# A change to a kernel

A Trainium2 kernel in raw Bass. Each change is traced through the code before it is run; then its result is given, and at the end why.

## The inputs

From the reference program:

~~~python
kernel_name = 'mk_xattn_ffn_d4_seqx_r8_5d6018'
~~~

The reference program's inputs, by name, type and shape:

~~~text
x: float32 [2, 512, 128]
ctx_768: float32 [2, 77, 96]
mask_BxS_bf1: bool [2, 512]
mask_BxS2_bf1: bool [2, 77]
mask_BxS2_bk0: bool [2, 77]
L0_xattn_Wq: float32 [128, 128]
L0_xattn_Wk: float32 [96, 128]
L0_xattn_Wv: float32 [96, 128]
L0_xattn_W_film_in: float32 [128, 256]
L0_xattn_b_film_in: float32 [256]
L0_xattn_W_film_out: float32 [128, 256]
L0_xattn_b_film_out: float32 [256]
L0_xattn_g_norm_in: float32 [128]
L0_xattn_b_norm_in: float32 [128]
L0_xattn_g_norm_out: float32 [128]
L0_xattn_b_norm_out: float32 [128]
L0_xattn_g_ffn: float32 [128]
L0_xattn_b_ffn: float32 [128]
L0_xattn_W1: float32 [128, 512]
L0_xattn_b1: float32 [512]
L0_xattn_W2: float32 [512, 128]
L0_xattn_b2: float32 [128]
L0_xattn_log_dt: float32 [128]
L0_xattn_A_re: float32 [128, 64]
L0_xattn_A_im: float32 [128, 64]
L0_xattn_C_re: float32 [128, 64]
L0_xattn_C_im: float32 [128, 64]
L0_xattn_D_skip: float32 [128]
L0_xattn_mod_gate: float32 []
L0_ffn_Wq: float32 [128, 1024]
L0_ffn_bq: float32 [1024]
L0_ffn_Wk: float32 [128, 1024]
L0_ffn_bk: float32 [1024]
L0_ffn_Wv: float32 [128, 1024]
L0_ffn_bv: float32 [1024]
L0_ffn_Wr: float32 [128, 16]
L0_ffn_br: float32 [16]
L0_ffn_Wo: float32 [256, 128]
L0_ffn_bo: float32 [128]
L1_xattn_Wq: float32 [128, 128]
L1_xattn_Wk: float32 [128, 96]
L1_xattn_Wv: float32 [128, 96]
L1_xattn_Wo: float32 [128, 128]
L1_ffn_signatures_raw: float32 [64, 128]
L1_ffn_knot_values: float32 [8]
L1_ffn_temperature: float32 [1]
L1_ffn_compress_w1: float32 [128, 32]
L1_ffn_compress_b1: float32 [32]
L1_ffn_compress_w2: float32 [32, 2]
L1_ffn_compress_b2: float32 [2]
L1_ffn_spline_w1: float32 [64, 2, 16]
L1_ffn_spline_b1: float32 [64, 16]
L1_ffn_spline_w2: float32 [64, 16, 1]
L1_ffn_spline_b2: float32 [64, 1]
L1_ffn_directions: float32 [64, 128]
L1_ffn_norm_gamma: float32 [128]
L1_ffn_norm_beta: float32 [128]
L1_ffn_output_scale: float32 [1]
L2_xattn_ln_x_g: float32 [96]
L2_xattn_ln_x_b: float32 [96]
L2_xattn_ln_l_g: float32 [128]
L2_xattn_ln_l_b: float32 [128]
L2_xattn_qn_g: float32 [64]
L2_xattn_kn_g: float32 [64]
L2_xattn_Wq: float32 [128, 128]
L2_xattn_Wkv: float32 [256, 96]
L2_xattn_Wlkv: float32 [256, 128]
L2_xattn_Wo: float32 [128, 128]
L2_xattn_bo: float32 [128]
L2_ffn_router_w: float32 [8, 128]
L2_ffn_expert_bias: float32 [8]
L2_ffn_w1: float32 [8, 256, 128]
L2_ffn_w3: float32 [8, 256, 128]
L2_ffn_w2: float32 [8, 128, 256]
L2_ffn_sw1: float32 [2, 256, 128]
L2_ffn_sw3: float32 [2, 256, 128]
L2_ffn_sw2: float32 [2, 128, 256]
L3_xattn_Wq: float32 [128, 1024]
L3_xattn_Wk: float32 [96, 1024]
L3_xattn_Wv: float32 [96, 1024]
L3_xattn_Wo: float32 [1024, 128]
L3_xattn_bo: float32 [128]
L3_ffn_W_fc: float32 [512, 128]
L3_ffn_ln_w: float32 [512]
L3_ffn_ln_b: float32 [512]
L3_ffn_W_proj: float32 [128, 512]
~~~

## The kernel

This version passes the check below. Parts that the changes do not touch are left out, as marked.

~~~python
import numpy as np
import concourse.bass as bass
from concourse import mybir
from contextlib import ExitStack
F32 = mybir.dt.float32
U32 = mybir.dt.uint32
I32 = mybir.dt.int32
U8 = mybir.dt.uint8
ALU = mybir.AluOpType
ACT = mybir.ActivationFunctionType
AX = mybir.AxisListType
P = 128
NB, S, D = 2, 512, 128
NT = NB * S // P
TB = S // P
NC, DC = 77, 96
TOK = NB * S
# ... lines 18 to 24 left out
NE, NSH, HE = 8, 2, 256
H3, D3 = 16, 64
# ... lines 27 to 57 left out
def program(nc, A, out):
    ctx = ExitStack()
    with ctx:
# ... lines 61 to 64 left out
        bank = [ctx.enter_context(nc.psum_tensor(f"bank{i}", [P, 512], F32)) for i in range(8)]
        arenaA, arenaB = sb("arenaA", P, 12288), sb("arenaB", P, 14592)
        def part(region, at, *shape):
            n = int(np.prod(shape))
            v = region[:, at:at + n]
            if len(shape) == 1:
                return v
            names = "abcd"[:len(shape)]
            return v.rearrange(f"p ({' '.join(names)}) -> p {' '.join(names)}", **dict(zip(names, shape)))
# ... lines 74 to 91 left out
        X = sb("X", P, NT, D)
        xn = sb("xn", P, NT, D)
        xnT = sb("xnT", P, TOK)
# ... lines 95 to 108 left out
        ln_moments, ln_rstd, ln_done = sem("ln_moments"), sem("ln_rstd"), sem("ln_done")
        ln_turned, ln_T = sem("ln_turned"), sem("ln_T")
# ... lines 111 to 129 left out
            def link(self, ins):
                self.n += 1
                ins.then_inc(self.s, 1)
                self.eng.wait_ge(self.s, self.n)
        def bc(col, *shape):
            while len(col.shape) < len(shape):
                col = col.unsqueeze(len(col.shape))
            return col.broadcast_to(list(shape))
# ... lines 138 to 145 left out
        def vec_moments(st, src, which=range(NB)):
            for b in which:
                for t in range(b * TB, (b + 1) * TB):
                    ins = nc.vector.bn_stats(stats[:, t, :], src[:, t, :])
                st.link(ins)
                vec_aggregate(b)
# ... lines 152 to 161 left out
        def vec_normalise(dve, i, src, dst, which=range(NB)):
            for b in which:
                dve.wait_ge(ln_rstd, NB * i + b + 1)
                for t in range(b * TB, (b + 1) * TB):
                    nc.vector.tensor_scalar(dst[:, t, :], src[:, t, :], mv[:, t, 0:1], rstd[:, t:t + 1],
                                            ALU.subtract, ALU.mult).then_inc(ln_done, 1)
        def vec_normalise_add(dve, i, src, g, which):
            for b in which:
# ... lines 170 to 172 left out
                for t in r:
                    nc.vector.scalar_tensor_tensor(tmp[:, t, :], src[:, t, :], mv[:, t, 0:1], g, ALU.subtract, ALU.mult).then_inc(ln_done, 1)
                for t in r:
                    dve.wait_ge(ln_done, NT * LN_ADDED[i - 1] + t + 1)
# ... lines 177 to 181 left out
        def pool_add_row(pool, row, after):
            pool.wait_ge(ln_done, after)
            nc.gpsimd.tensor_tensor(X[:], X[:], bm(row, NT), ALU.add).then_inc(row_added, 1)
        def pe_turn(pe, done, before, src, which=range(NB), banks=(0, 1)):
            for t in range(which[0] * TB, (which[-1] + 1) * TB):
                pe.wait_ge(done, before + t + 1)
                ins = nc.tensor.transpose(bank[banks[t // TB]][:, (t % TB) * P:(t % TB + 1) * P], src[:, t, :], ident)
                if t % TB == TB - 1:
                    ins.then_inc(ln_turned, 1)
# ... lines 191 to 193 left out
        def act_turned(act, n, scale=None, bias=None, which=range(NB), banks=(0, 1)):
            for b in which:
                act.wait_ge(ln_turned, NB * n + b + 1)
                dst = xnT[:, b * S:(b + 1) * S]
                if scale is None:
                    ins = nc.scalar.copy(dst, bank[banks[b]][:])
                elif bias is None:
                    ins = nc.scalar.activation(dst, bank[banks[b]][:], ACT.Copy, scale=scale)
                else:
                    ins = nc.scalar.activation(dst, bank[banks[b]][:], ACT.Identity, scale=scale, bias=bias)
                ins.then_inc(ln_T, 1)
# ... lines 205 to 226 left out
        xt = sb("xt", P, NT, D)
# ... lines 228 to 299 left out
        def pe_scores0(pe):
            for t in range(NT):
                if t == 0:
                    pe.wait_ge(ctx0_copy, 2 + H0)
                if t % TB == 0:
                    pe.wait_ge(ln_T, t // TB + 1)
# ... lines 306 to 343 left out
        def vec_weight0(dve, st, g):
# ... lines 345 to 347 left out
            nc.vector.tensor_tensor(w0[:, r], w0[:, r], bc(tmask[:, r], P, 2, H0), ALU.mult).then_inc(w_ready, 1)
# ... lines 349 to 354 left out
        def act_sums0(act, g):
            act.wait_ge(top_ready, g + 1)
            act.wait_ge(e0_ready, 2 * g + 2)
            for t in GROUPS[g]:
                for h in range(H0):
                    ins = nc.scalar.activation(s0[:, t, h, 0:KEEP], top0[:, t, h, :], ACT.Exp, scale=SC0, bias=nb0[:, t, h:h + 1],
                                               accum_out=sum0[:, t, h:h + 1])
# ... lines 362 to 533 left out
        def act_s4_columns(act):
# ... lines 535 to 537 left out
            A_(hh4[:, :, 0:LA // 2], vH[:, :, LA // 2:0:-1], ACT.Sin, scale=V["lowturn"], bias=V["qturn"]).then_inc(s4_act, 1)
# ... lines 539 to 543 left out
        def act_s4_turns(act):
            A_ = nc.scalar.activation
            act.wait_ge(s4_vec, V_GC)
            A_(gg4[:], gg4[:], ACT.Sin, scale=-TURN, bias=V["qturn"]).then_inc(s4_act, 1)
            act.wait_ge(s4_vec, V_GS)
            A_(sG, sG, ACT.Sin, scale=-TURN, bias=V["oturn"]).then_inc(s4_act, 1)
# ... lines 550 to 587 left out
        def pe_dft_x(pe, b, chunks):
            pe.wait_ge(*loaded["dft"])
            for q4 in chunks:
                pe.wait_ge(xk_ready, b * TB + q4 + 1)
# ... lines 592 to 655 left out
        def pool_skip(pool, st, b):
# ... lines 657 to 662 left out
            tt(tmp[:, r], tmp[:, r], xn[:, r], ALU.add).then_inc(skip_ready, 1)
# ... lines 664 to 676 left out
        def pe_ffn0_up(pe, b):
# ... lines 678 to 681 left out
            pe.wait_ge(ln_T, NB * 1 + b + 1)
# ... lines 683 to 696 left out
        def act_ffn0(act):
            n = 0
            for b in range(NB):
                act_turned(act, 1, V["g_ffn"], V["b_ffn"], [b])
                for c in range(4):
                    act.wait_ge(ff_mm, n + 1)
                    nc.scalar.activation(hT0[:, c, b * S:(b + 1) * S], bank[4 + n % 4][:], ACT.Gelu,
                                         bias=V["b1"][:, c:c + 1]).then_inc(ff_gelu, 1)
# ... lines 705 to 749 left out
        def pe_route(pe):
            for b in range(NB):
                pe.wait_ge(ln_T, NB * 2 + b + 1)
                nc.tensor.matmul(bank[2 + b][0:HF, :], wr, xnT[:, b * S:(b + 1) * S], start=True, stop=True).then_inc(route_pe, 1)
# ... lines 754 to 793 left out
        def act_route(act):
            act.wait_ge(route_vec, 2)
            nc.scalar.activation(dt2[:], dt2[:], ACT.Exp, accum_out=gsum[:]).then_inc(rt_exp, 1)
# ... lines 797 to 807 left out
        def pe_qk0(pe, b):
            pe.wait_ge(heads_ready, b + 1)
            pe.wait_ge(heads_act, b + 1)
            for pair in range(2):
                for w in range(2):
# ... lines 813 to 817 left out
                    nc.tensor.matmul(bank[2 + n % 4][:], wsel[:, b, w, 2 * pair:2 * pair + 2, :].rearrange("p j c -> p (j c)"),
                                     xnT[:, b * S:(b + 1) * S], start=True, stop=True).then_inc(qk_mm, 1)
# ... lines 820 to 828 left out
        def act_qk0(act):
            n = 0
            for b in range(NB):
                for pair in range(2):
                    for w, (dst, sc) in enumerate(((qT, DF ** -0.5), (kT, 1.0))):
                        act.wait_ge(qk_mm, n + 1)
                        nc.scalar.activation(dst[:, b, pair, :], bank[2 + n % 4][:], ACT.Identity, scale=sc,
                                             bias=bsel[:, b, pair, w:w + 1]).then_inc(qk_ready, 1)
# ... lines 837 to 905 left out
        def vec_attend0(dve, st):
            Vv = nc.vector
            for n in range(NU + 4):
                if n < NU:
                    t, pair = n // 2, n % 2
                    for i in range(2):
                        h = 2 * pair + i
                        dve.wait_ge(sc_mm, 2 * n + i + 1)
                        Vv.tensor_reduce(nmax0[:, t, h:h + 1], bank[2 * (n % 2) + i][:], AX.X, ALU.max, negate=True).then_inc(sc_max, 1)
                m = n - 1
                if 0 <= m < NU:
                    t, hs = m // 2, slice(2 * (m % 2), 2 * (m % 2) + 2)
                    dve.wait_ge(sc_exp, 2 * (m + 1))
                    Vv.reciprocal(rinv0[:, t, hs], rsum0[:, t, hs]).then_inc(rinv_ready, 1)
# ... lines 920 to 949 left out
        def act_attend0(act):
            for n in range(NU + 2):
# ... lines 952 to 957 left out
                if n < NU:
# ... lines 959 to 961 left out
                    for i in range(2):
                        h = 2 * pair + i
                        act.wait_ge(sc_max, 2 * n + i + 1)
                        nc.scalar.activation(pb0[:, n % 2, i, :], bank[2 * (n % 2) + i][:], ACT.Exp, bias=nmax0[:, t, h:h + 1],
                                             accum_out=rsum0[:, t, h:h + 1]).then_inc(sc_exp, 1)
# ... lines 967 to 972 left out
        def pool_bias(pool, i, row, ready):
            pool.wait_ge(ln_done, NT * (i + 1))
# ... lines 975 to 1007 left out
        def pe_l1x(pe):
            for b in range(NB):
                pe_turn(pe, ln_done, NT * 4, xn, [b])
                pe_spin(6, 2)
                pe.wait_ge(ln_T, NB * 3 + b + 1)
# ... lines 1013 to 1041 left out
        def act_l1x(act):
# ... lines 1043 to 1048 left out
            for t in range(NT):
                nc.scalar.activation(e1[:, t, :], s1[:, t, :], ACT.Exp, scale=r1[:, t // TB:t // TB + 1], bias=mx1[:, t:t + 1],
                                     accum_out=rs1[:, t:t + 1]).then_inc(e1_ready, 1)
# ... lines 1052 to 1058 left out
        def vec_l1x(dve, st):
# ... lines 1060 to 1076 left out
            Vv.tensor_tensor(mx1[:].rearrange("p (b q) -> p b q", b=NB), mx1[:].rearrange("p (b q) -> p b q", b=NB),
                             bc(r1[:], P, NB, TB), ALU.mult).then_inc(l1x_vec, 1)
            for b, r in enumerate(halves()):
# ... lines 1080 to 1086 left out
                vec_moments(st, X, [b])
# ... lines 1088 to 1107 left out
        def vec_sigs(dve, st):
# ... lines 1109 to 1115 left out
            st.link(Vv.tensor_reduce(sig[:, 0:NCL], sg.rearrange("p (c j) -> p c j", c=NCL), AX.X, ALU.add))
# ... lines 1117 to 1120 left out
            Vv.reciprocal(rden[:], rden[:]).then_inc(sig_ready, 1)
        def pe_l1f(pe):
            pe.wait_ge(sig_ready, 1)
            for b in range(NB):
                pe.wait_ge(ln_T, NB * 4 + b + 1)
                for q4 in range(TB):
                    t = b * TB + q4
                    ins = nc.tensor.matmul(bank[2 + b][:, q4 * NG:(q4 + 1) * NG], xnT[:, t * P:(t + 1) * P], sig[:], start=True, stop=True)
                ins.then_inc(l1f_pe, 1)
            for b in range(NB):
                nc.tensor.matmul(bank[4 + b][0:CMP, :], V["cw1"], xnT[:, b * S:(b + 1) * S], start=True, stop=True).then_inc(l1f_pe, 1)
# ... lines 1132 to 1141 left out
            for b in range(NB):
                pe.wait_ge(l1f_vec, 4 + b)
                for q4 in range(TB):
                    ins = nc.tensor.transpose(bank[b][0:NTL, q4 * P:(q4 + 1) * P], oh1[:, b * TB + q4, :], ident)
# ... lines 1146 to 1156 left out
        def act_l1f(act):
            act.wait_ge(l1f_vec, 1)
            nc.scalar.activation(sg, sc1[:, :, 0:NCL], ACT.Exp, scale=-1.0).then_inc(l1f_act, 1)
            for b in range(NB):
                act.wait_ge(l1f_pe, b + 3)
                nc.scalar.activation(hT1[:, b * S:(b + 1) * S], bank[4 + b][0:CMP, :], ACT.Gelu, bias=V["cb1"][0:CMP]).then_inc(l1f_act, 1)
# ... lines 1163 to 1165 left out
            nc.scalar.activation(sg, cand, ACT.Exp, scale=-1.0).then_inc(l1f_act, 1)
# ... lines 1167 to 1176 left out
        def vec_gates(st):
# ... lines 1178 to 1181 left out
            L(Vv.reciprocal(fr, sg))
            L(Vv.tensor_scalar(fr, fr, float(KN - 1), None, ALU.mult))
            L(Vv.tensor_tensor(pick[:, :, :, 1:], fr.unsqueeze(3).broadcast_to([P, NT, TPC, KN - 2]), row(V["iota8"][:, 1:KN - 1]), ALU.is_ge))
            L(Vv.tensor_reduce(lo, pick[:, :, :, 1:], AX.X, ALU.add))
# ... lines 1186 to 1188 left out
            L(Vv.tensor_reduce(vl, held, AX.X, ALU.add))
            L(Vv.tensor_tensor(held, pick, row(kd[:]), ALU.mult))
            L(Vv.tensor_reduce(dv, held, AX.X, ALU.add))
            L(Vv.tensor_tensor(dv, fr, dv, ALU.mult))
            L(Vv.tensor_tensor(ga, vl, dv, ALU.add))
        def first_best(st, vals, best, onehot):
            Vv = nc.vector
            rev = bm(V["rev8"], NT)
            st.link(Vv.tensor_reduce(best[:], vals[:], AX.X, ALU.max))
            st.link(Vv.tensor_tensor(onehot[:], vals[:], bc(best[:], P, NT, 8), ALU.is_equal))
            st.link(Vv.tensor_tensor(onehot[:], onehot[:], rev, ALU.mult))
            st.link(Vv.tensor_reduce(best[:], onehot[:], AX.X, ALU.max))
            st.link(Vv.tensor_tensor(onehot[:], onehot[:], bc(best[:], P, NT, 8), ALU.is_equal))
        def vec_l1f(dve, st):
# ... lines 1203 to 1213 left out
            for t in range(NT):
                ins = Vv.tensor_tensor(oh1[:, t].rearrange("p (c j) -> p c j", c=NCL), sc1[:, t, NCL:NG].rearrange("p (c j) -> p c j", c=NCL),
                                       bc(ocl[:, t], P, NCL, TPC), ALU.mult)
            st.link(ins)
            Vv.tensor_reduce(cand, oh1[:].rearrange("p t (c j) -> p t j c", c=NCL), AX.X, ALU.add).then_inc(l1f_vec, 1)
# ... lines 1219 to 1221 left out
            for r in halves():
                for t in range(r.start, r.stop):
                    ins = Vv.tensor_tensor(oh1[:, t].rearrange("p (c j) -> p c j", c=NCL), bm(osl[:, t], NCL), bc(ocl[:, t], P, NCL, TPC), ALU.mult)
# ... lines 1225 to 1227 left out
            for b, r in enumerate(halves()):
                dve.wait_ge(l1f_act, 9 + 2 * b)
                h, x, g = hh1[:, r], hx1[:, r], got[:, r]
                Vv.tensor_tensor(h, g[:, :, 0:G_], bc(comp[:, r, 0], P, TB, G_), ALU.mult)
                st.link(Vv.tensor_tensor(x, g[:, :, G_:2 * G_], bc(comp[:, r, 1], P, TB, G_), ALU.mult))
# ... lines 1233 to 1235 left out
                st.link(Vv.tensor_reduce(mag[:, r], h, AX.X, ALU.add))
                st.link(Vv.tensor_tensor(mag[:, r], mag[:, r], g[:, :, 4 * G_], ALU.add))
                st.link(Vv.tensor_scalar(mag[:, r], mag[:, r], V["oscale"], None, ALU.mult))
                for t in range(r.start, r.stop):
                    ins = Vv.scalar_tensor_tensor(xt[:, t, :], got[:, t, 4 * G_ + 1:TABW], mag[:, t:t + 1], xn[:, t, :], ALU.mult, ALU.add)
                st.link(ins)
                vec_moments(st, xt, [b])
# ... lines 1243 to 1268 left out
        sc2 = [part(v[:].rearrange("p t d -> p (t d)"), 0, TB * H2, NC) for v in (xt, xn)]
# ... lines 1270 to 1315 left out
        def vec_c2_squares(dve, st):
            dve.wait_ge(c2_copy, 2)
            st.link(nc.vector.tensor_tensor(sqc[:], kvc[:, :, 0:D], kvc[:, :, 0:D], ALU.mult))
            nc.vector.tensor_reduce(ssc[:].rearrange("p b h -> p (b h)"), sqc[:].rearrange("p b (h c) -> p (b h) c", h=H2), AX.X, ALU.add).then_inc(c2_stats, 1)
# ... lines 1320 to 1324 left out
        def vec_c2_scale(dve):
            dve.wait_ge(c2_powers, 2)
            for b in range(NB):
                kk = kvc[:, b, 0:D].rearrange("p (h c) -> p h c", h=H2)
                ins = nc.vector.tensor_tensor(kk, kk, bc(ssc[:, b], NC, H2, D2), ALU.mult)
# ... lines 1330 to 1338 left out
        def vec_latents(dve):
            dve.wait_ge(twice_ready, 2)
            for t in range(NT):
                nc.vector.tensor_scalar(tmp2[:, t, :], X[:, t, :], mv[:, t, 0:1], mv2[:, t:t + 1], ALU.subtract, ALU.mult).then_inc(ln_done, 1)
        def pe_qkv2(pe):
            at = NB * DC
            for t in range(NT):
                if t % TB == 0:
                    pe.wait_ge(ln_T, NB * 5 + t // TB + 1)
                if t >= 4:
                    pe.wait_ge(qkv2_copy, t - 3)
                nc.tensor.matmul(bank[2 + t % 4][:, 0:3 * D], xnT[:, t * P:(t + 1) * P], packed["l2"][:, at:at + 3 * D],
# ... lines 1351 to 1354 left out
            for w in range(2):
                for b in range(NB):
                    pe.wait_ge(qk2_scaled, b + 1)
                    for q4 in range(TB):
                        ins = nc.tensor.transpose(bank[2 * w + b][:, q4 * P:(q4 + 1) * P], qkv2[:, b * TB + q4, w * D:(w + 1) * D], ident)
                    ins.then_inc(qk2_turned, 1)
        def act_qkv2(act):
# ... lines 1362 to 1366 left out
            for w, (dst, g) in enumerate(((qT2, qn2[:]), (kT2, V["kn"]))):
# ... lines 1368 to 1370 left out
        def vec_qkv2(dve, st):
            for b in range(NB):
# ... lines 1373 to 1375 left out
                nc.vector.tensor_reduce(ss2[:, r].rearrange("p t g -> p (t g)"), sq2[:, r].rearrange("p t (g c) -> p (t g) c", c=D2),
                                        AX.X, ALU.add).then_inc(ss2_ready, 1)
            for b in range(NB):
                r = range(b * TB, (b + 1) * TB)
                dve.wait_ge(inv2_ready, b + 2)
                for t in r:
                    v = qkv2[:, t, 0:2 * D].rearrange("p (g c) -> p g c", c=D2)
                    ins = nc.vector.tensor_tensor(v, v, bc(inv2[:, t], P, 2 * H2, D2), ALU.mult)
# ... lines 1384 to 1395 left out
        def pe_attend2(pe):
            pe.wait_ge(c2_copy, 3)
            for b in range(NB):
                pe.wait_ge(qkT2_ready, b + 1)
                for q4 in range(TB):
                    for h in range(H2):
                        r, t = slice(D2 * h, D2 * (h + 1)), b * TB + q4
                        ins = nc.tensor.matmul(bank[4 + b * H2 + h][:, q4 * NC:(q4 + 1) * NC], qT2[r, t * P:(t + 1) * P], kcT[r, b, :],
                                               start=True, stop=True)
                        if q4 == TB - 1:
                            ins.then_inc(c2_mm, 1)
            pe.wait_ge(qkT2_ready, 4)
            for n in range(NT + 3):
# ... lines 1409 to 1415 left out
                if n == NT + 1:
                    pe_turn(pe, ln_done, NT * 8, xn, [0])
# ... lines 1418 to 1459 left out
        def vec_attend2(dve, st):
# ... lines 1461 to 1467 left out
            for b in range(NB):
                ins = Vv.tensor_reduce(nmb[:, b].rearrange("p h q -> p (h q)"), sc2[b], AX.X, ALU.max, negate=True)
            st.link(ins)
            for n in range(NT + 4):
                if n < NT:
                    for h in range(H2):
                        dve.wait_ge(a2_mm, H2 * n + h + 1)
                        ins = Vv.tensor_reduce(nma[:, n, h:h + 1], score2(n, h)[:], AX.X, ALU.max, negate=True)
# ... lines 1476 to 1478 left out
                if 0 <= t < NT:
                    dve.wait_ge(a2_cexp, t + 1)
                    st.link(Vv.tensor_reduce(rsb[:, t], pc2[:, t % 2], AX.X, ALU.add))
                    st.link(Vv.tensor_tensor(rsa[:, t], rsa[:, t], rsb[:, t], ALU.add))
                    Vv.reciprocal(ri2[:, t], rsa[:, t]).then_inc(rinv_ready, 1)
# ... lines 1484 to 1502 left out
                if n == TB + 3:
                    dve.wait_ge(x2_added, TB)
                    vec_moments(st, X, [0])
# ... lines 1506 to 1508 left out
                if n == NT:
                    vec_normalise(dve, 8, X, xn, [0])
        def act_attend2(act):
            for n in range(NT + 2):
# ... lines 1513 to 1518 left out
                if n < NT:
# ... lines 1520 to 1522 left out
                    for h in range(H2):
                        nc.scalar.activation(pb2[:, n % 2, h, :], score2(n, h)[:], ACT.Exp, bias=nm2[:, n, h:h + 1],
                                             accum_out=rsa[:, n, h:h + 1]).then_inc(a2_exp, 1)
                    act.wait_ge(a2_shift, n + 1)
                    nc.scalar.activation(pc2[:, n % 2], pc2[:, n % 2], ACT.Exp).then_inc(a2_cexp, 1)
# ... lines 1528 to 1534 left out
                    nc.scalar.copy(pcT2[0:NC, t % 2, :], bank[5][0:NC, 0:H2 * P]).then_inc(pc2_act, 1)
        def pool_attend2(pool):
            for n in range(NT):
                pool.wait_ge(a2_max, n + 1)
                if n >= 2:
                    pool.wait_ge(a2_turned, 3 * (n - 1))
                nc.gpsimd.tensor_tensor(pc2[:, n % 2], ctx2(n), bc(nm2[:, n, :], P, H2, NC), ALU.add).then_inc(a2_shift, 1)
        NX = NE + NSH
        WE = 3 * HE
# ... lines 1544 to 1554 stand in the diff
                if n == 0:
                    pe.wait_ge(ln_T, NB * 6 + 1)
                    pe.wait_ge(*loaded["moe"])
                if n == 2:
                    pe_turn(pe, ln_done, NT * 8, xn, [1], TURN8)
                    pe.wait_ge(ln_T, NB * 6 + 2)
                if n == 4:
                    for t in range(NT):
# ... lines 1563 to 1585 stand in the diff
            for n in range(4 * NX):
                if n % 2 == 0 and n < 4:
                    act_turned(act, 6, which=[n // 2], banks=TURN8)
# ... lines 1589 to 1595 stand in the diff
        def vec_best_two(dve, st):
            Vv = nc.vector
            dve.wait_ge(lg_mm, 1)
            st.link(Vv.tensor_tensor(lg[:], bank[7][:, 0:NT * NE].rearrange("p (t e) -> p t e", e=NE), bm(V["ebias"], NT), ALU.add))
            for t in range(NT):
                ins = Vv.max(m8[:, t, :], lg[:, t, :])
            st.link(ins)
            Vv.tensor_tensor(e2x[:], m8[:, :, 1], m8[:, :, 0], ALU.subtract).then_inc(lg_diff, 1)
        def vec_best_places(st):
# ... lines 1605 to 1608 left out
        def vec_best_weights(dve, st):
# ... lines 1610 to 1612 left out
            st.link(Vv.reciprocal(wa[:], wb[:]))
            st.link(Vv.tensor_tensor(wb[:], e2x[:], wa[:], ALU.mult))
        def vec_combine(st):
            Vv = nc.vector
            for i, (dst, w) in enumerate(((cw, wa), (cwb, wb))):
                st.link(Vv.tensor_tensor(dst[:], bm(V["iota8"], NT), bc(ixf[:, :, i], P, NT, NE), ALU.is_equal))
                st.link(Vv.tensor_tensor(dst[:], dst[:], bc(w[:], P, NT, NE), ALU.mult))
            st.link(Vv.tensor_tensor(cw[:], cw[:], cwb[:], ALU.add))
        def vec_moe(dve, st):
# ... lines 1622 to 1646 stand in the diff
                    vec_best_two(dve, st)
                if n == 5:
                    vec_best_places(st)
                if n == 6:
# ... lines 1651 to 1659 stand in the diff
        vws = part(packed["dft"], 0, 2, 2, NB, D)
        HB3 = [(0, 6), (6, 11), (11, 16)]
        p3 = part(arenaB, 0, 3, H3, NC)
        pT3 = part(arenaB, 3 * HK3, 2, CK3, P)
        mx3, sm3 = part(arenaB, 6400, 3, H3), part(arenaB, 6448, 3, H3)
        kv3_mm, kv3_copy, f3_mm, f3_copy, vw3_out, vw3_in = sem("kv3_mm"), sem("kv3_copy"), sem("f3_mm"), sem("f3_copy"), [sem("vw3_out_even"), sem("vw3_out_odd")], sem("vw3_in")
        s3_mm, s3_max, s3_exp, s3_norm, s3_turned, pT3_act, pT3_dve, y3_mm, x3_added = (
            sem(n) for n in ("s3_mm", "s3_max", "s3_exp", "s3_norm", "s3_turned", "pT3_act", "pT3_dve", "y3_mm", "x3_added"))
        def pe_fold3(pe, first, last):
            for n in range(first, last + 1):
# ... lines 1670 to 1676 left out
                if c >= first:
# ... lines 1678 to 1682 left out
                    for i, r in enumerate(rows):
                        nc.tensor.matmul(bank[4 + i][:, 0:NB * NC], V["wqT3"][r, cc], k3[r, c % 2, :], start=True, stop=True).then_inc(f3_mm, 1)
                    for b in range(NB):
                        for i, r in enumerate(rows):
# ... lines 1687 to 1690 left out
        def act_fold3(act, first, last):
            for n in range(first, last + 1):
# ... lines 1693 to 1700 left out
                if c >= first:
                    for i in range(2):
                        act.wait_ge(f3_mm, 4 * c + i + 1)
                        nc.scalar.activation(f3[:, :, 2 * c + i, :], bank[4 + i][:, 0:NB * NC].rearrange("p (b k) -> p b k", b=NB), ACT.Copy,
# ... lines 1705 to 1710 left out
        def sync_fold3(sp):
            for c in range(H3 // 2):
                sp.wait_ge(f3_copy, 4 * c + 4)
                for i in range(2):
                    h = 2 * c + i
                    for b in range(NB):
                        sp.dma_start(A["vw_scratch"][b, h * NC:(h + 1) * NC, :], vws[0:NC, c % 2, i, b]).then_inc(vw3_out[c % 2], 16)
            for c in range(2):
                sp.wait_ge(vw3_out[c], 16 * H3)
            full = HK3 // P
            for b in range(NB):
# ... lines 1722 to 1738 stand in the diff
                t = n - 2
                if 0 <= t < NT:
                    pe.wait_ge(s3_norm, t + 1)
                    pf = p3[:, t % 3].rearrange("p h k -> p (h k)")
                    for g in range(3):
                        if t:
                            if g < 2:
# ... lines 1746 to 1751 stand in the diff
                        ins.then_inc(s3_turned, 1)
                if n == NT + 2:
                    pe.wait_ge(s3_exp, 3 * NT)
                    pe_turn(pe, ln_done, NT * 10, xn, [0])
                t = n - 3
# ... lines 1757 to 1762 stand in the diff
                        w = min(P, HK3 - c * P)
                        ins = nc.tensor.matmul(bank[6 + t % 2][:, 0:P], pT3[0:w, t % 2, c, :], vw3[0:w, t // TB, c, :],
                                               start=(c == 0), stop=(c == CK3 - 1))
# ... lines 1766 to 1774 stand in the diff
                    for i, (h0, h1) in enumerate(HB3):
                        act.wait_ge(s3_max, 3 * n + i + 1)
                        for h in range(h0, h1 if i < 2 else h0):
                            ins = nc.scalar.activation(p3[:, n % 3, h, :], bank[i][:, (h - h0) * NC:(h - h0 + 1) * NC], ACT.Exp,
                                                       bias=mx3[:, n % 3, h:h + 1], accum_out=sm3[:, n % 3, h:h + 1])
                        if i == 2:
                            ins = nc.scalar.activation(p3[:, n % 3, h0:h1, :], p3[:, n % 3, h0:h1, :], ACT.Exp)
                        ins.then_inc(s3_exp, 1)
                t = n - 2
                if 0 <= t < NT:
                    for g in range(2):
                        act.wait_ge(s3_turned, 3 * t + g + 1)
                        if t >= 2:
                            act.wait_ge(y3_mm, t - 1)
# ... lines 1789 to 1795 stand in the diff
                        dve.wait_ge(s3_turned, 3 * (n - 2))
                    for i, (h0, h1) in enumerate(HB3):
                        dve.wait_ge(s3_mm, 3 * n + i + 1)
                        s = bank[i][:, 0:(h1 - h0) * NC].rearrange("p (h k) -> p h k", k=NC)
                        ins = Vv.tensor_reduce(mx3[:, n % 3, h0:h1], s, AX.X, ALU.max, negate=True)
                        if i == 2:
                            st.link(ins)
# ... lines 1803 to 1815 stand in the diff
                    dve.wait_ge(s3_turned, 3 * t + 3)
                    if t >= 2:
                        dve.wait_ge(y3_mm, t - 1)
                    Vv.tensor_copy(pT3[:, t % 2, 8, :], bank[5][:, 0:P])
                    Vv.tensor_copy(pT3[0:LASTW, t % 2, 9, :], bank[5][0:LASTW, P:2 * P]).then_inc(pT3_dve, 1)
                t = n - 4
                if 0 <= t < NT:
                    if t == 0:
# ... lines 1824 to 1826 left out
                if n == 5 + (TB - 1):
                    dve.wait_ge(x3_added, TB)
                    vec_moments(st, X, [0])
                if n == 6 + (TB - 1):
                    vec_normalise(dve, 10, X, xn, [0])
# ... lines 1832 to 1844 left out
        def act_weights3(act):
            act.wait_ge(*loaded["l3f"])
            for i in range(2):
                ins = nc.scalar.activation(arenaB[:, 4928 + HID3 * i:4928 + HID3 * (i + 1)], tern[i], ACT.Abs, accum_out=wsum[:, i:i + 1])
# ... lines 1849 to 1857 left out
        def vec_gamma3(dve, st):
            dve.wait_ge(w3_act, 2)
            st.link(nc.vector.tensor_scalar(wgam[:], wgam[:], 1.0 / HID3, 1e-6, ALU.mult, ALU.add))
            nc.vector.reciprocal(wgam[:], wgam[:]).then_inc(w3_act, 1)
# ... lines 1862 to 1872 left out
        def pe_l3f(pe):
            pe.wait_ge(tern_ready, 1)
            for n in range(NT + 4):
                if n < NT:
                    if n == TB:
                        pe_turn(pe, ln_done, NT * 10, xn, [1])
                    pe.wait_ge(ln_T, NB * 8 + n // TB + 1)
                    if n >= 2:
                        pe.wait_ge(g3_ready, n - 1)
                    nc.tensor.matmul(bank[2 + n % 2][:], xnT[:, n * P:(n + 1) * P], V["wfcT"], start=True, stop=True).then_inc(h3_mm, 1)
# ... lines 1883 to 1901 left out
        def act_l3f(act):
            for n in range(NT + 3):
                if n < NT:
                    if n % TB == 0:
                        act_turned(act, 8, which=[n // TB])
# ... lines 1907 to 1911 left out
                if 0 <= t < NT:
# ... lines 1913 to 1915 left out
                    for c in range(2):
                        ins = nc.scalar.activation(g3T[:, t % 3, c * P:(c + 1) * P], bank[4 + 2 * (t % 2)][:, c * P:(c + 1) * P], ACT.Identity,
                                                   scale=V["ln3w"][:, c:c + 1], bias=V["ln3b"][:, c:c + 1])
# ... lines 1919 to 1924 left out
        def vec_l3f(dve, st):
            Vv = nc.vector
            for n in range(NT + 4):
# ... lines 1928 to 1937 left out
                if n == 1:
                    vec_normalise(dve, 10, X, xn, [1])
# ... lines 1940 to 1955 left out
        def _(sp):
            sync_loads(sp)
            sync_fold3(sp)
            for b, q0, q1 in STORES:
                sp.wait_ge(x4_added, b * TB + q1)
                for g, r in enumerate(quarters()):
# ... lines 1962 to 1964 left out
        def _(pe):
            pe_dt(pe)
            pe_ctx0(pe)
            pe_turn(pe, ln_done, NT * 0, xn)
# ... lines 1969 to 1989 left out
            pe_turn(pe, ln_done, NT * 1, tmp2, [0])
            pe_ffn0_up(pe, 0)
            pe_turn(pe, ln_done, NT * 1, tmp2, [1])
# ... lines 1993 to 1998 left out
            pe_turn(pe, ln_done, NT * 3, xn)
# ... lines 2000 to 2006 left out
            pe_turn(pe, ln_done, NT * 5, xn)
            pe_l1f(pe)
            pe_spin(1, 5, S)
            pe_turn(pe, ln_done, NT * 7, tmp2)
# ... lines 2011 to 2016 left out
        def _(act):
            st = Steps(act, act_step)
            act_ctx0(act)
            act_turned(act, 0)
# ... lines 2021 to 2065 left out
            act_turned(act, 2)
# ... lines 2067 to 2070 left out
            act_turned(act, 4)
            act_l1f(act)
            act_turned(act, 5, V["lnl_g"], V["lnl_b"])
# ... lines 2074 to 2119 left out
        def _(dve):
            st = Steps(dve, dve_step)
            dve.wait_ge(*loaded["cols"])
            vec_moments(st, X, [0])
            vec_dt(dve)
            vec_moments(st, X, [1])
            vec_dt_row(dve)
            vec_normalise(dve, 0, X, xn)
# ... lines 2128 to 2154 left out
            vec_normalise(dve, 1, xt, tmp2, [0])
            vec_xt(dve, st, 1, range(2))
            vec_normalise(dve, 1, xt, tmp2, [1])
            vec_ffn0(dve, st)
            vec_normalise(dve, 3, X, xn)
# ... lines 2160 to 2162 left out
            vec_normalise(dve, 4, X, xn, [1])
            vec_l1x(dve, st)
            vec_normalise(dve, 5, X, xn)
            vec_l1f(dve, st)
            for b in range(NB):
                vec_normalise_add(dve, 2, xt, V["gam1"], [b])
                dve.wait_ge(x_final, NB + b + 1)
                vec_moments(st, X, [b])
            vec_latents(dve)
            vec_qkv2(dve, st)
# ... lines 2173 to 2181 stand in the diff
            vec_l3f(dve, st)
def _packed(I):
    f = np.float32
    def pad(a):
        a = np.asarray(a, f)
        o = np.zeros((P, a.shape[1]), f)
        o[:a.shape[0]] = a
        return o
# ... lines 2190 to 2241 left out
    it["moe"] = np.concatenate([np.concatenate([w1[e].T, w3[e].T, chunks(w2[e].T)], 1) for e in range(NE + NSH)], 1)
# ... lines 2243 to 2268 left out
~~~

## The check

Each version is built for the chip and then run in the instruction-level simulator with its race detector on. The run must end, and the outputs must be finite and agree with the reference within bounds. A version can fail by a data race, a semaphore race, a deadlock, NaN or inf, wrong values, a read of memory that it has not written, or a refusal by the build. The simulator fills memory that was never written with NaN and refuses most reads of bytes that still belong to an earlier tile.

## Change 1, to the kernel above

~~~diff
--- before.py
+++ after.py
@@ -1544,11 +1544,15 @@
         lg, m8, ix8, ixf = sb("lg", P, NT, NE), sb("m8", P, NT, 8), sb("ix8", P, NT, 8, dt=U32), sb("ixf", P, NT, 8)
         e2x, wa, wb = sb("e2x", P, NT), sb("wa", P, NT), sb("wb", P, NT)
         cw, cwb = sb("cw", P, NT, NE), sb("cwb", P, NT, NE)
-        hid2 = part(arenaB, 0, 2, 2, S)
-        sil2 = part(arenaB, 2048, 3, S)
+        hid2 = part(arenaB, 6528, 2, 2, S)
+        xt_flat = xt[:].rearrange("p t d -> p (t d)")
+        sil2 = [part(arenaB, 8576, S), part(xt_flat, 0, S), part(xt_flat, S, S)]
         lg_mm, lg_diff, lg_exp = sem("lg_mm"), sem("lg_diff"), sem("lg_exp")
         up_mm, silu_ready, hid_ready, down_mm, moe_added = sem("up_mm"), sem("silu_ready"), sem("hid_ready"), sem("down_mm"), sem("moe_added")
-        EXPERTS = (NE,) + tuple(range(NE)) + (NE + 1,)
+        LATER = tuple(range(NE)) + (NE + 1,)
+        STEPS2 = [(NE, 0), (NE, 1)] + [(e, 0) for e in LATER] + [(e, 1) for e in LATER]
+        FIRST_DONE = 1 + len(LATER)
+        TURN_AT, AHEAD3 = 30, {32: (0, 0), 33: (0, 1), 34: (0, 2), 35: (1, 2), 36: (1, 0), 37: (1, 1)}
         TURN8 = (0, 7)
         def pe_moe(pe):
             for n in range(4 * NX + 2):
@@ -1563,23 +1567,27 @@
                         ins = nc.tensor.matmul(bank[7][:, t * NE:(t + 1) * NE], xnT[:, t * P:(t + 1) * P], V["router"], start=True, stop=True)
                     ins.then_inc(lg_mm, 1)
                 if n < 4 * NX:
-                    e, b, c = EXPERTS[n // 4], n // 2 % 2, n % 2
+                    (e, b), c = STEPS2[n // 2], n % 2
                     w = V["moe"][:, e * WE:(e + 1) * WE]
                     if n >= 2:
                         pe.wait_ge(hid_ready, n - 1)
                     nc.tensor.matmul(bank[n % 2][:], w[:, c * P:(c + 1) * P], xnT[:, b * S:(b + 1) * S], start=True, stop=True).then_inc(up_mm, 1)
                     nc.tensor.matmul(bank[2 + n % 2][:], w[:, HE + c * P:HE + (c + 1) * P], xnT[:, b * S:(b + 1) * S],
                                      start=True, stop=True).then_inc(up_mm, 1)
+                if n == TURN_AT:
+                    pe_turn(pe, ln_done, NT * 9, xn, [0], TURN3)
+                if n in AHEAD3:
+                    pe_scores3_ahead(pe, n - min(AHEAD3), *AHEAD3[n])
                 if n >= 3 and n % 2 == 1:
                     m = (n - 3) // 2
-                    e = EXPERTS[m // 2]
+                    e = STEPS2[m][0]
                     w = V["moe"][:, e * WE:(e + 1) * WE]
                     pe.wait_ge(hid_ready, 2 * m + 2)
-                    if m >= 3:
-                        pe.wait_ge(moe_added, m - 2)
+                    if m >= 2:
+                        pe.wait_ge(moe_added, m - 1)
                     for q4 in range(TB):
                         for c in range(2):
-                            ins = nc.tensor.matmul(bank[4 + m % 3][:, q4 * P:(q4 + 1) * P], hid2[:, m % 2, c, q4 * P:(q4 + 1) * P],
+                            ins = nc.tensor.matmul(bank[4 + m % 2][:, q4 * P:(q4 + 1) * P], hid2[:, m % 2, c, q4 * P:(q4 + 1) * P],
                                                    w[:, 2 * HE + c * P:2 * HE + (c + 1) * P], start=(c == 0), stop=(c == 1))
                     ins.then_inc(down_mm, 1)
         def act_moe(act):
@@ -1589,7 +1597,9 @@
                 act.wait_ge(up_mm, 2 * n + 1)
                 if n >= 3:
                     act.wait_ge(hid_ready, n - 2)
-                nc.scalar.activation(sil2[:, n % 3, :], bank[n % 2][:], ACT.Silu).then_inc(silu_ready, 1)
+                nc.scalar.activation(sil2[n % 3], bank[n % 2][:], ACT.Silu).then_inc(silu_ready, 1)
+                if n == TURN_AT:
+                    act_turned(act, 7, which=[0], banks=TURN3)
         def pool_moe(pool):
             pool.wait_ge(lg_diff, 1)
             nc.gpsimd.tensor_tensor(e2x[:], V["euler"].broadcast_to([P, NT]), e2x[:], ALU.pow).then_inc(lg_exp, 1)
@@ -1622,25 +1632,25 @@
             Vv = nc.vector
             for n in range(4 * NX + 4):
                 if n < 4 * NX:
-                    b, c, m = n // 2 % 2, n % 2, n // 2
+                    c, m = n % 2, n // 2
                     dve.wait_ge(silu_ready, n + 1)
                     dve.wait_ge(up_mm, 2 * n + 2)
                     if m >= 2:
                         dve.wait_ge(down_mm, m - 1)
-                    Vv.tensor_tensor(hid2[:, m % 2, c, :], sil2[:, n % 3, :], bank[2 + n % 2][:], ALU.mult).then_inc(hid_ready, 1)
+                    Vv.tensor_tensor(hid2[:, m % 2, c, :], sil2[n % 3], bank[2 + n % 2][:], ALU.mult).then_inc(hid_ready, 1)
                 if n >= 4 and n % 2 == 0:
                     m = (n - 4) // 2
-                    e, b = EXPERTS[m // 2], m % 2
+                    e, b = STEPS2[m]
                     dve.wait_ge(down_mm, m + 1)
                     if m >= 2:
-                        dve.wait_ge(moe_added, m - 1)
+                        dve.wait_ge(moe_added, m)
                     if e < NE:
                         for q4 in range(TB):
                             t = b * TB + q4
-                            ins = Vv.scalar_tensor_tensor(X[:, t, :], bank[4 + m % 3][:, q4 * P:(q4 + 1) * P], cw[:, t, e:e + 1], X[:, t, :],
+                            ins = Vv.scalar_tensor_tensor(X[:, t, :], bank[4 + m % 2][:, q4 * P:(q4 + 1) * P], cw[:, t, e:e + 1], X[:, t, :],
                                                           ALU.mult, ALU.add)
                     else:
-                        ins = Vv.tensor_tensor(X[:, b * TB:(b + 1) * TB, :], bank[4 + m % 3][:].rearrange("p (q d) -> p q d", d=D),
+                        ins = Vv.tensor_tensor(X[:, b * TB:(b + 1) * TB, :], bank[4 + m % 2][:].rearrange("p (q d) -> p q d", d=D),
                                                X[:, b * TB:(b + 1) * TB, :], ALU.add)
                     ins.then_inc(moe_added, 1)
                 if n == 4:
@@ -1651,9 +1661,15 @@
                     vec_best_weights(dve, st)
                 if n == 7:
                     vec_combine(st)
+                if n == 2 * FIRST_DONE + 5:
+                    dve.wait_ge(moe_added, FIRST_DONE + 1)
+                    vec_moments(st, X, [0])
+                if n == 2 * FIRST_DONE + 7:
+                    vec_normalise(dve, 9, X, xn, [0])
+                if n in AHEAD3:
+                    vec_shift3(dve, st, n - min(AHEAD3), *AHEAD3[n])
                 if n == 4 * NX:
-                    dve.wait_ge(moe_added, 2 * NX - 1)
-                    vec_moments(st, X, [0])
+                    vec_norm3(dve, st, 0)
         f3 = part(arenaB, 9400, NB, H3, NC)
         vw3 = part(arenaB, 11864, NB, CK3, D)
         k3, v3 = part(packed["dft"], 1024, 2, NB * NC), part(packed["dft"], 1024 + 2 * NB * NC, 2, NB * NC)
@@ -1722,17 +1738,53 @@
                 sp.dma_start(vw3[:, b, 0:full, :], A["vw_scratch"][b, 0:full * P, :].rearrange("(c p) d -> p c d", p=P)).then_inc(vw3_in, 16)
                 sp.dma_start(vw3[0:HK3 - full * P, b, full, :], A["vw_scratch"][b, full * P:HK3, :]).then_inc(vw3_in, 16)
         TURN3 = (6, 7)
+        def pe_scores3_ahead(pe, s, t, i):
+            if s == 0:
+                pe.wait_ge(vw3_in, 16 * 4)
+                pe.wait_ge(ln_T, NB * 7 + 1)
+            if s >= 2:
+                pe.wait_ge(s3_max, s - 1)
+            h0, h1 = HB3[i]
+            nc.tensor.matmul(bank[6 + s % 2][:, 0:(h1 - h0) * NC], xnT[:, t * P:(t + 1) * P],
+                             f3[:, 0, h0:h1, :].rearrange("p h k -> p (h k)"), start=True, stop=True).then_inc(s3_mm, 1)
+        def vec_shift3(dve, st, s, t, i):
+            h0, h1 = HB3[i]
+            dve.wait_ge(s3_mm, s + 1)
+            v = bank[6 + s % 2][:, 0:(h1 - h0) * NC].rearrange("p (h k) -> p h k", k=NC)
+            ins = nc.vector.tensor_reduce(mx3[:, t, h0:h1], v, AX.X, ALU.max, negate=True)
+            if t == 0 or i == 2:
+                st.link(ins)
+                ins = nc.vector.tensor_tensor(p3[:, t, h0:h1, :], v, bc(mx3[:, t, h0:h1], P, h1 - h0, NC), ALU.add)
+            ins.then_inc(s3_max, 1)
+        def vec_norm3(dve, st, t):
+            Vv = nc.vector
+            dve.wait_ge(s3_exp, 3 * t + 3)
+            h0 = HB3[2][0] if t else 0
+            st.link(Vv.tensor_reduce(sm3[:, t % 3, h0:H3], p3[:, t % 3, h0:H3, :], AX.X, ALU.add))
+            st.link(Vv.reciprocal(sm3[:, t % 3], sm3[:, t % 3]))
+            Vv.tensor_tensor(p3[:, t % 3], p3[:, t % 3], bc(sm3[:, t % 3], P, H3, NC), ALU.mult).then_inc(s3_norm, 1)
+        def act_exps3_ahead(act):
+            act.wait_ge(s3_max, 3)
+            nc.scalar.activation(p3[:, 0], p3[:, 0], ACT.Exp).then_inc(s3_exp, 3)
+            h0, h1 = HB3[2]
+            act.wait_ge(s3_max, 4)
+            nc.scalar.activation(p3[:, 1, h0:h1, :], p3[:, 1, h0:h1, :], ACT.Exp).then_inc(s3_exp, 1)
+            for i, (h0, h1) in enumerate(HB3[:2]):
+                act.wait_ge(s3_max, 5 + i)
+                for h in range(h0, h1):
+                    ins = nc.scalar.activation(p3[:, 1, h, :], bank[6 + i][:, (h - h0) * NC:(h - h0 + 1) * NC], ACT.Exp,
+                                               bias=mx3[:, 1, h:h + 1], accum_out=sm3[:, 1, h:h + 1])
+                ins.then_inc(s3_exp, 1)
         def pe_attend3(pe):
-            pe.wait_ge(vw3_in, 16 * 4)
-            for n in range(NT + 3):
-                if n in (0, 2):
-                    pe_turn(pe, ln_done, NT * 9, xn, [n // 2], TURN3)
-                if n in (0, TB):
-                    pe.wait_ge(ln_T, NB * 7 + n // TB + 1)
+            for n in range(2, NT + 3):
+                if n == TB:
+                    pe.wait_ge(s3_exp, 3 * 2)
+                    pe_turn(pe, ln_done, NT * 9, xn, [1], TURN3)
+                    pe.wait_ge(ln_T, NB * 7 + 2)
                 if n < NT:
                     b = n // TB
                     for i, (h0, h1) in enumerate(HB3):
-                        if n:
+                        if n > 2:
                             pe.wait_ge(s3_exp, 3 * (n - 1) + i + 1)
                         nc.tensor.matmul(bank[i][:, 0:(h1 - h0) * NC], xnT[:, n * P:(n + 1) * P],
                                          f3[:, b, h0:h1, :].rearrange("p h k -> p (h k)"), start=True, stop=True).then_inc(s3_mm, 1)
@@ -1746,6 +1798,8 @@
                                 pe.wait_ge(pT3_act, 2 * (t - 1) + g + 1)
                             else:
                                 pe.wait_ge(pT3_dve, t)
+                        elif g:
+                            pe.wait_ge(moe_added, 2 * NX - 2 + g)
                         for c in range(4 * g, min(4 * g + 4, CK3)):
                             w = min(P, HK3 - c * P)
                             ins = nc.tensor.transpose(bank[3 + g][0:w, (c % 4) * P:(c % 4 + 1) * P], pf[:, c * P:c * P + w], ident)
@@ -1757,6 +1811,8 @@
                 if 0 <= t < NT:
                     pe.wait_ge(pT3_act, 2 * t + 2)
                     pe.wait_ge(pT3_dve, t + 1)
+                    if t == 0:
+                        pe.wait_ge(s3_exp, 3 + 2)
                     if t >= 2:
                         pe.wait_ge(x3_added, t - 1)
                     for c in range(CK3):
@@ -1766,9 +1822,10 @@
                     ins.then_inc(y3_mm, 1)
         LASTW = HK3 - (CK3 - 1) * P
         def act_attend3(act):
-            for n in range(NT + 2):
-                if n in (0, 2):
-                    act_turned(act, 7, which=[n // 2], banks=TURN3)
+            act_exps3_ahead(act)
+            for n in range(2, NT + 2):
+                if n == TB:
+                    act_turned(act, 7, which=[1], banks=TURN3)
                 if n < NT:
                     if n >= 3:
                         act.wait_ge(s3_turned, 3 * (n - 2))
@@ -1789,7 +1846,7 @@
                         nc.scalar.copy(pT3[:, t % 2, 4 * g:4 * g + 4, :], bank[3 + g][:].rearrange("p (c q) -> p c q", q=P)).then_inc(pT3_act, 1)
         def vec_attend3(dve, st):
             Vv = nc.vector
-            for n in range(NT + 4):
+            for n in range(2, NT + 4):
                 if n < NT:
                     if n >= 3:
                         dve.wait_ge(s3_norm, n - 2)
@@ -1803,13 +1860,12 @@
                             ins = Vv.tensor_tensor(p3[:, n % 3, h0:h1, :], s, bc(mx3[:, n % 3, h0:h1], P, h1 - h0, NC), ALU.add)
                         ins.then_inc(s3_max, 1)
                 t = n - 1
-                if 0 <= t < NT:
-                    dve.wait_ge(s3_exp, 3 * t + 3)
-                    h0, h1 = HB3[2]
-                    st.link(Vv.tensor_reduce(sm3[:, t % 3, h0:h1], p3[:, t % 3, h0:h1, :], AX.X, ALU.add))
-                    st.link(Vv.reciprocal(sm3[:, t % 3], sm3[:, t % 3]))
-                    Vv.tensor_tensor(p3[:, t % 3], p3[:, t % 3], bc(sm3[:, t % 3], P, H3, NC), ALU.mult).then_inc(s3_norm, 1)
-                if n == 1:
+                if t < NT:
+                    vec_norm3(dve, st, t)
+                if n == 2:
+                    dve.wait_ge(moe_added, 2 * NX)
+                    vec_moments(st, X, [1])
+                if n == 3:
                     vec_normalise(dve, 9, X, xn, [1])
                 t = n - 2
                 if 0 <= t < NT:
@@ -2173,9 +2229,6 @@
             vec_attend2(dve, st)
             vec_normalise(dve, 8, X, xn, [1])
             vec_moe(dve, st)
-            vec_normalise(dve, 9, X, xn, [0])
-            dve.wait_ge(moe_added, 2 * NX)
-            vec_moments(st, X, [1])
             vec_attend3(dve, st)
             dve.wait_ge(x3_added, NT)
             vec_tile_moments(st, X, NT - 1)
~~~

### Trace

1. Diff, in order.
 - Buffers: `hid2` moves to arenaB 6528..8576. `sil2` becomes arenaB 8576..9088 plus the two halves of `xt`. `EXPERTS` gives way to `STEPS2`.
 - `pe_moe`: new (e, b) order, down banks 4 and 5 with `moe_added` m-1, a turn at n=30, six score matmuls at n=32..37.
 - `act_moe`: `sil2[n % 3]`, `act_turned(7)` at n=30.
 - `vec_moe`: two down banks, moments at n=25, normalise at n=27, `vec_shift3` at n=32..37, `vec_norm3(0)` at n=40.
 - New helpers on banks 6 and 7, `p3`, `mx3`, `sm3`, with `s3_mm`, `s3_max`, `s3_exp` (one increment of 3), `s3_norm`.
 - `pe/act/vec_attend3` start at n=2. The b=1 turn moves to n=4. The second half's moments go to n=2 and its normalise to n=3. Three main-body lines go.

2. Space. `p3` is 3*16*77 = 3696, so 0..3696. `pT3` is 2*10*128 = 2560, ending at 6256. `mx3` and `sm3` end at 6448 and 6496. `hid2` starts at 6528; `sil2[0]` ends at 9088. `f3` is 9400..11864 and `vw3` ends at 14424, below 14592. The moe and layer-3 pieces do not overlap. Earlier tenants of 6528..9088 and any load landing there are in left-out lines.

3. `xt` as scratch. `sc2[0]` lives in `xt`. Can ACT's Silu n=1 overwrite it while Pool reads it? ACT waited `a2_shift, n + 1` through n=7 before `act_moe`, so the Pool reads are finished. The DVE maximum over `sc2[b]` is linked before the DVE work behind those shifts. No printed line reads `xt` later. Reuse of `sil2[n % 3]` waits `hid_ready, n - 2`, the consumer of n-3. Closed.

4. `STEPS2` has 2+9+9 = 20 entries: m=0 is b0, m=1 is b1, m=2..10 b0, m=11..19 b1. At DVE n=24 m=10 is added. At n=25 `moe_added, FIRST_DONE + 1` = 11 covers all b0 additions. Expert 0 is first used at m=2, DVE n=8, after `vec_combine` at n=7. Each addition with m>=2 waits for m earlier ones, so X at m=2 sees m=0 finished.

5. Two down banks. PE at n=2m+3 writes bank 4+m%2, last read by addition m-2, and waits `moe_added, m - 1`, exactly that. Addition m-2 is at DVE n=2m, which needs `up_mm` 4m+2 and `down_mm` m-1, issued by PE at n=2m and 2m-1. No cycle. Trips: m=2 (PE 7) wants 1, from DVE 4; m=10 (PE 23) wants 9, from DVE 20; m=19 (PE 41) wants 18, from DVE 38. `hid2[m % 2]` is guarded by `down_mm, m - 1`.

6. Early turn. DVE n=27 writes `xn` half 0 and brings `ln_done` to 76. PE n=30 waits up to 72+4. PE's up matmul at n=30 needs only `hid_ready` 29, so DVE is not held. Bank 6 no longer receives down results; `ln_turned` becomes 15, and ACT waits NB*7+1 = 15. ACT's copy into `xnT` 0..512 follows b0 readers, the last at PE n=21 (m=10). The Trainium skill says matmuls complete in program order, so the turn's increment covers them. Later matmuls read 512..1024.
 `ln_rstd` 19 must come from an engine not behind ACT's n=30. Its producer's lines are left out. If ACT produced it after `act_moe` this would hang; nothing printed shows that.

7. Ahead scores. s=0..5 use banks 6,7,6,7,6,7 for (0,0),(0,1),(0,2),(1,2),(1,0),(1,1). s=0 waits `ln_T` 15, so ACT has emptied bank 6. Bank 7's logits were read at DVE n=4, long before `hid_ready` 32. s=2 waits `s3_max` 1, s=3 waits 2, s=4 waits 3, s=5 waits 4: each is the previous user of its bank. For s<=3 the increment sits on the addition after a linked reduce, so both reads are done.
 DVE n=32 waits `s3_mm` 1, issued at PE n=32. PE n=34 wants `s3_max` 1. PE n=37 wants 4, given at DVE n=35. No cycle. The widest score is 6*77 = 462 columns, in one bank.
 `vw3_in` 64 is now needed at PE n=32. `sync_fold3` depends on `f3_copy` and on `sync_loads`; the fold calls and the loads' waits are left out. `f3` already lay clear of the old `hid2` and `sil2`, which fits folding before moe, without proving it.

8. ACT ahead. `s3_max` 3 covers all three additions of t=0; one exp covers `p3[:, 0]` and adds 3. `s3_max` 4 covers (1,2). Values 5 and 6 cover maxima of banks 6 and 7, matching `bank[6 + i]`. `s3_exp` becomes 3, 4, 5, 6.
 Is `.then_inc(s3_exp, 3)` legal? The Trainium skill's overview gives compute semaphores an increment of 1. Whether a larger one is refused is not stated, and no printed compute instruction uses one. This stays a build risk, not a shown fault. Numerically it is consistent: all of t=0 is one instruction.

9. `vec_norm3(0)` at n=40 waits `s3_exp` 3. ACT has only to finish Silu 39, fed by PE n=39. It reduces heads 0..16 as no accumulator filled `sm3[:, 0]`. For t=1 it reduces only 11..16; ACT's accumulators gave 0..11. DVE n=42 then adds m=19.

10. `pe_attend3` n=2: banks 0..2 without a wait. PE waited `hid_ready` 40 at n=41, covering the DVE reads and, through `silu_ready`, ACT's reads of banks 0 and 1. `s3_mm` reaches 7..9, as DVE's 3*2+i+1 asks. Transposes: bank 3 is free by the same wait; banks 4 and 5 wait `moe_added` 19 and 20, for m=18 and m=19. DVE gives both before attend3.

11. n=3: scores wait `s3_exp` 7..9 from ACT n=2. y for t=0 goes to bank 6 after `s3_exp` 5, the exp of bank 6. n=4: the turn uses bank 7 after `s3_exp` 6. It wants `ln_done` 80, made at DVE n=3, which needs `s3_norm` 1, `s3_turned` 3, scores from PE n=3 and `s3_exp` 9: all before PE n=4. `ln_T` 16 is waited before y for t=1 enters bank 7. ACT n=4 waits `ln_turned` 16.
 `p3[:, 0]` and `sm3[:, 0]` are rewritten at n=3 behind `s3_turned` 3. X half 1 moments wait `moe_added` 20. Last trip: `t < NT` stops norm at n=8, t=7, and PE n=10 does y for t=7.

12. Operands: each shift or reduce takes at most one PSUM tensor, Pool gets none, helper names are bound before the engine bodies run, and outputs are fp32.

13. No printed line yields a fault. The riskiest new access is reuse of banks 6 and 7, closed by `s3_max, s - 1` and by `s3_exp` 5 and 6. Remaining risk: the increment of 3, hidden placement of folds and loads, and earlier tenants of arenaB 6528..9088. The forecast is that the version passes.

Verdict before the run: it passes the check (chance of passing: 74 in 100).

### Result

The version passed the check. It also gave the right result on a Trainium2 chip.

## Why change 1 passed

A near version failed with a data race:

~~~text
RaceCondition: Single-core race (core 0)
READ(X) without proper synchronization with prior op WRITE(X) which is DVE instruction #954, but this READ is only synchronized with DVE instructions through #953.
Prior Instruction I-5940 : DVE TensorScalarPtr wait:S[moe_added]>=1 out=[dt.float32@X_set:[[1024, 128], [1, 128]]] in=[dt.float32@bank4_set:[[512, 128], [1, 128]], dt.float32@cw_set:[[64, 128], [1, 1]], dt.float32@X_set:[[1024, 128], [1, 128]]] op0=AluOpType.mult reverse0=False op1=AluOpType.add reverse1=False apply_transpose=False is_tensor_scalar_addr=False is_scalar_tensor_tensor=True is_tensor_tensor_scan=False negate_second_output=False 
[cut]
~~~

From that version to this one:

~~~diff
--- before.py
+++ after.py
@@ -1644,5 +1644,5 @@
                     dve.wait_ge(down_mm, m + 1)
                     if m >= 2:
-                        dve.wait_ge(moe_added, m - 1)
+                        dve.wait_ge(moe_added, m)
                     if e < NE:
                         for q4 in range(TB):
~~~

The easiest place to break was the X accumulation in `vec_moe`. The old order made b alternate, so addition m shared its half of X with m-2, and a count of m-1 covered that. `STEPS2` puts m=2..10 all on b=0 and m=11..19 all on b=1. Within each run, after its first step (m=3..10 and m=12..19), addition m now reads what m-1 wrote, so it needs m finished additions: `dve.wait_ge(moe_added, m)`.

The near version kept `m - 1`. Its message names a prior write of X from `bank4` and `cw` that carries `wait:S[moe_added]>=1`. That is m=2 (expert 0, bank 4+0). The reader is cut off. It is likely m=3, the same tile of X, waiting only for 2, which covers m=0 and m=1. The message says the read is synchronised only through #953, one short of #954. With `m`, m=3 waits for 3 and m=2 is included.

The deciding rule is in the Trainium skill's Vector engine page: the pipeline drain does not make a same-engine read-after-write safe. The message applies the same rule. The code supplies the counts. The version passed in the simulator and gave the right result on the chip. The near version on a chip: not run.

The trace in hindsight. The forecast was right. Step 4 holds the deciding fact, "Each addition with m>=2 waits for m earlier ones", but applies it only to m=2 after m=0. The new adjacent pair m=2, m=3 on one half is not named, and step 13 ranks banks 6 and 7 as riskiest instead. The result settles the open doubts for this version: step 8's increment of 3 builds and runs, the `ln_rstd` producer of step 6 does not hang, and the fold and load placement of steps 2 and 7 holds. Steps 2, 6 and 7 rested partly on left-out lines.

To carry over. When a loop over accumulations is reordered so that consecutive steps update the same tile, recount each same-engine wait against the nearest earlier write of that tile; a count that fitted alternating tiles is one too small.
